# A change to a kernel

A Trainium2 kernel in raw Bass for eight cores. Each change is traced through the code before it is run; then its result is given, and at the end why.

## The inputs

From the reference program:

~~~python
kernel_name = 'mk_macaron_d2_jaxref_1024_4e0655'
~~~

The reference program's inputs, by name, type and shape, before any split over the cores:

~~~text
L0_attn_x: float32 [8, 4096, 1024]
L0_attn_c_attn_w: float32 [3072, 1024]
L0_attn_c_attn_b: float32 [3072]
L0_attn_c_proj_w: float32 [1024, 1024]
L0_attn_c_proj_b: float32 [1024]
L0_ffn_W1: float32 [4096, 1024]
L0_ffn_b1: float32 [4096]
L0_ffn_W2: float32 [1024, 4096]
L0_ffn_b2: float32 [1024]
L0_ffn_scale: float32 []
L1_attn_W_in: float32 [1024, 4232]
L1_attn_conv_w: float32 [2176, 16]
L1_attn_conv_b: float32 [2176]
L1_attn_dt_bias: float32 [8]
L1_attn_A_log: float32 [8]
L1_attn_D: float32 [8]
L1_attn_init_states: float32 [8, 256, 64]
L1_attn_norm_w: float32 [2048]
L1_attn_W_out: float32 [2048, 1024]
L1_attn_W_nl: float32 [1024, 1024]
L1_attn_b_nl: float32 [1024]
L1_ffn_w_freq_real: float32 [1024, 1024]
L1_ffn_w_freq_imag: float32 [1024, 1024]
L1_ffn_bias: float32 [1024]
~~~

## The kernel

This version passes the check below. Parts that the changes do not touch are left out, as marked.

~~~python
from contextlib import ExitStack, contextmanager
import numpy as np
import ml_dtypes
import concourse.bass as bass
import concourse.mybir as mybir
from concourse.bass_utils import run_bass_kernel_spmd
F32 = mybir.dt.float32
BF16 = mybir.dt.bfloat16
AF = mybir.ActivationFunctionType
ALU = mybir.AluOpType
AX = mybir.AxisListType
BF = ml_dtypes.bfloat16
D = 1024
T = 4096
# ... lines 15 to 43 left out
def _all_parts(v):
    v = np.asarray(v, np.float32).reshape(1, -1)
    return np.ascontiguousarray(np.broadcast_to(v, (128, v.shape[1])))
# ... lines 47 to 52 left out
def host_prep(inp):
# ... lines 54 to 59 left out
    sh["scale_pp"] = np.ascontiguousarray(
        np.broadcast_to(np.asarray(inp["L0_ffn_scale"], np.float32), (128, 1)))
# ... lines 62 to 92 left out
class Sig:
    def __init__(self, g, name, *dims, step=1):
        self.sem = g.nc.alloc_semaphore(name=name)
        g.sems.append(self.sem)
        self.dims = dims
        self.step = step
        self.inc = (self.sem, step)
        self.all = (self.sem, step * int(np.prod(dims)))
    def __call__(self, *idx):
        n = 0
        for i, d in zip(idx, self.dims):
            assert 0 <= i < d
            n = n * d + i
        return (self.sem, (n + 1) * self.step)
def dma_sig(g, name, *dims):
    return Sig(g, name, *dims, step=16)
class Globals:
    def __init__(self, nc, es):
        self.nc, self.es = nc, es
        self.dr, self.sb, self.ps = {}, {}, {}
# ... lines 113 to 117 left out
    def din(self, name, shape, dt=F32):
        self.dr[name] = self.nc.dram_tensor(name, list(shape), dt, kind="ExternalInput").ap()
    def dscr(self, name, shape, dt=F32):
        self.dr[name] = self.nc.dram_tensor(name, list(shape), dt, kind="Internal").ap()
    def S(self, name, shape, dt=F32):
        self.sb[name] = self.es.enter_context(
            self.nc.sbuf_tensor("sb_" + name, list(shape), dt))
        return self.sb[name]
# ... lines 126 to 132 left out
def memory(g):
# ... lines 134 to 166 left out
    g.dscr("eo_hbm", [16, 1024], BF16)
# ... lines 168 to 174 left out
    g.S("idb", [128, 128], BF16)
# ... lines 176 to 179 left out
        g.ps[i] = g.es.enter_context(g.nc.psum_tensor(f"p{i}", [128, 512], F32))
def phase_init(g):
    nc, sb = g.nc, g.sb
    ones = Sig(g, "in_ones", 1)
    cvals = [1e-5, -0.5, 0.5, -1.0, 2.0, 1.0, 30.0, 0.0]
    for i, v in enumerate(cvals):
        nc.const_aps.register(F32, v, sb["consts"][:, i:i + 1])
    with nc.Block() as block:
        @block.gpsimd
        def _(h):
            for i, v in enumerate(cvals):
                h.memset(sb["consts"][:, i:i + 1], v)
            h.memset(sb["onesb"][:, :], 1.0)
            h.memset(sb["idb"][:, :], 1.0)
            h.memset(sb["idf"][:, :], 1.0)
            h.memset(sb["maskb"][:, :], 0.0).then_inc(*ones.inc)
            h.wait_ge(*ones(0))
            for n in ("idb", "idf"):
                h.affine_select(sb[n][:, :], sb[n][:, :], pattern=[[1, 128]],
                                compare_op=ALU.is_equal, fill=0.0, base=0, channel_multiplier=-1)
            h.affine_select(sb["maskb"][:, :], sb["maskb"][:, :], pattern=[[-1, 128]],
                            compare_op=ALU.is_ge, fill=-1e30, base=0, channel_multiplier=1)
class RowNorm:
    def __init__(self, g, tag, nt, src=None, slots=2, rs=None, tile=None, ready=None):
        self.g, self.src, self.slots = g, src, slots
        if src is not None:
# ... lines 206 to 210 left out
        self.xn = g.S(tag + "_xn", [128, 2 * 1024], BF16)
# ... lines 212 to 217 left out
        self.normed = Sig(g, tag + "_normed", nt)
        self.turned = Sig(g, tag + "_turned", nt)
        self.copied = Sig(g, tag + "_copied", nt)
# ... lines 221 to 225 left out
        return self.rs[:, q * 2:q * 2 + 1], self.rs[:, q * 2 + 1:q * 2 + 2]
    def load(self, h, t):
        if t >= self.slots:
            h.wait_ge(*self.normed(t - self.slots))
        h.dma_start(out=self.x_of(t), in_=self.src[t * 128:(t + 1) * 128, :]
                    ).then_inc(*self.loaded[t % self.slots].inc)
    def stats(self, h, t):
        q = t % 4
        st, mv = self.st[:, q * 12:q * 12 + 12], self.mv[:, q * 2:q * 2 + 2]
        h.wait_ge(*self.ready(t))
        for k in range(2):
            h.bn_stats(st[:, k * 6:k * 6 + 6],
                       self.x_of(t)[:, k * 512:k * 512 + 512]).then_inc(*self.stats_done.inc)
        h.wait_ge(*self.stats_done(t, 1))
        h.bn_aggr(mv, st).then_inc(*self.stats_done.inc)
    def root(self, h, t):
        q = t % 4
        mv = self.mv[:, q * 2:q * 2 + 2]
        rs, nm = self.rs_of(t)
        h.wait_ge(*self.stats_done(t, 2))
        h.tensor_scalar_add(mv[:, 1:2], mv[:, 1:2], 1e-5).then_inc(*self.rooted.inc)
        h.wait_ge(*self.rooted(t, 0))
        h.tensor_tensor(rs, mv[:, 1:2], self.g.sb["consts"][:, 1:2],
                        op=ALU.pow).then_inc(*self.rooted.inc)
        h.wait_ge(*self.rooted(t, 1))
        h.tensor_scalar(nm, mv[:, 0:1], -1.0, rs, op0=ALU.mult,
                        op1=ALU.mult).then_inc(*self.rooted.inc)
    def normal(self, h, t):
        s = (t % 2) * 1024
        rs, nm = self.rs_of(t)
        h.wait_ge(*self.rooted(t, 2))
        if t >= 2:
            h.wait_ge(*self.turned(t - 2))
        h.activation(out=self.xn[:, s:s + 1024], in_=self.x_of(t), func=AF.Identity,
                     scale=rs, bias=nm).then_inc(*self.normed.inc)
    def turn(self, h, t, bank, banks=2):
        s = (t % 2) * 1024
        pt = self.g.ps[bank][:, :].bitcast(BF16)
        h.wait_ge(*self.normed(t))
        if t >= banks:
            h.wait_ge(*self.copied(t - banks))
        for c in range(8):
            tr = h.transpose(pt[:, c * 128:(c + 1) * 128],
                             self.xn[:, s + c * 128:s + (c + 1) * 128], self.g.sb["idb"][:, :])
        tr.then_inc(*self.turned.inc)
    def copy_in(self, t, bank):
        return self.g.ps[bank][:, :].bitcast(BF16).rearrange("p (c w) -> p c w", c=8)
class Ffn0:
    def __init__(self, g, tag, src, dst):
        self.g, self.src, self.dst = g, src, dst
        self.w1 = g.S(tag + "_w1", [128, 8 * 4096], BF16)
        self.w2 = g.S(tag + "_w2", [128, 32 * 1024], BF16)
        self.ht = g.S(tag + "_ht", [128, 32 * 512], BF16)
        self.xlt = [g.S(tag + f"_xlt{i}", [128, 8 * 512], BF16) for i in range(2)]
        self.ln = RowNorm(g, tag + "_ln", 32, src=src)
        self.xr = g.S(tag + "_xr", [128, 2 * 1024])
        self.erow = g.S(tag + "_erow", [128, 4 * 1024], BF16)
        self.oc = g.S(tag + "_oc", [128, 64])
        self.b1 = g.S(tag + "_b1", [128, 32])
        self.sc = g.S(tag + "_scale", [128, 1])
        self.stage = [self.xr[:, 0:1024], self.xr[:, 1024:2048],
# ... lines 287 to 298 stand in the diff
        self.h_mm = Sig(g, tag + "_h_mm", 8, 32)
        self.h_act = Sig(g, tag + "_h_act", 8, 32)
        self.o_mm = Sig(g, tag + "_o_mm", 8, 4, 2)
        self.o_add = Sig(g, tag + "_o_add", 32, 2)
        self.r_in = [dma_sig(g, tag + f"_res_load{i}", 16) for i in range(2)]
        self.r_bias = Sig(g, tag + "_res_bias", 32)
        self.r_out = [dma_sig(g, tag + f"_res_store{i}", 16) for i in range(2)]
    def chunk(self, n):
        if n < 32:
            i, k = n // 8, n % 8
            return self.g.dr["w1t"][k * 128:(k + 1) * 128, i * 1024:(i + 1) * 1024]
        return self.g.dr["w2t"][(n - 32) * 128:(n - 31) * 128, :]
    def place(self, n):
        if n < 4:
# ... lines 313 to 324 stand in the diff
                h.wait_ge(*self.b2_in(0))
                h.tensor_scalar_mul(self.b2, self.b2, 0.5).then_inc(*self.b2_half.inc)
# ... lines 327 to 333 stand in the diff
        def weights(n):
            if n >= 8:
# ... lines 336 to 381 stand in the diff
        for i in range(2):
# ... lines 383 to 399 stand in the diff
                    mm = h.matmul(ps[n % 4][:, :],
                                  self.w1[:, k * 4096 + ht * 128:k * 4096 + ht * 128 + 128],
                                  xl[:, k * 512:(k + 1) * 512], start=(k == 0), stop=(k == 7))
# ... lines 403 to 408 stand in the diff
                        for half in range(2):
                            mm = h.matmul(ps[self.o_bank(0, i, half)][:, :],
                                          self.ht[:, k * 512 + i * 128:k * 512 + i * 128 + 128],
                                          self.w2[:, k * 1024 + half * 512:
                                                  k * 1024 + half * 512 + 512],
# ... lines 414 to 427 stand in the diff
                            if k >= 28:
                                h.wait_ge(*self.h_act(b, k))
                        mm = h.matmul(ps[4 + half][:, :],
                                      self.ht[:, k * 512 + i * 128:k * 512 + i * 128 + 128],
                                      self.w2[:, k * 1024 + half * 512:k * 1024 + half * 512 + 512],
# ... lines 433 to 445 stand in the diff
                h.wait_ge(*self.o_mm(b - 1, 3, 1))
            for ht in range(32):
                h.wait_ge(*self.h_mm(b, ht))
# ... lines 449 to 455 stand in the diff
        ps, ln = self.g.ps, self.ln
# ... lines 457 to 490 stand in the diff
                    self.erow[:, ip * 1024 + j:(ip + 1) * 1024:4],
                    self.oc[:, c * 8 + 4 + ip:c * 8 + 5 + ip],
# ... lines 493 to 505 stand in the diff
                        xr[:, half * 512:half * 512 + 512], ps[self.o_bank(b, i, half)][:, :], 0.5,
                        xr[:, half * 512:half * 512 + 512],
# ... lines 508 to 517 stand in the diff
            def _(h):
                self.sync(h)
            @block.gpsimd
            def _(h):
                self.gpsimd(h)
            @block.tensor
            def _(h):
                self.tensor(h)
            @block.scalar
            def _(h):
                self.scalar(h)
            @block.vector
            def _(h):
                self.vector(h)
def phase_qkv(g, kt, src):
    nc, sb, dr, ps = g.nc, g.sb, g.dr, g.ps
    wqk = g.S("qkv_wqk", [128, 8 * 2048], BF16)
    wv = g.S("qkv_wv", [128, 8 * 1024], BF16)
    wvn, wpj = kt[:, 0:8192], kt[:, 8192:16384]
    ln = RowNorm(g, "qkv_ln", 32, src=src)
    xlt = [g.S(f"qkv_xlt{i}", [128, 8 * 512], BF16) for i in range(2)]
    cs = g.S("qkv_cs", [128, 2 * 1024], BF16)
    tmp = [g.S(f"qkv_tmp{i}", [128, 512]) for i in range(8)]
    qst = [g.S(f"qkv_q{i}", [128, 8 * 512], BF16) for i in range(2)]
    vst = g.S("qkv_v", [128, 2 * 1024], BF16)
    bqk = g.S("qkv_bqk", [128, 16])
    bv = g.S("qkv_bv", [128, 8])
    bvb = g.S("qkv_bvb", [128, 8 * 128], BF16)
    small = [dma_sig(g, f"qkv_small{i}", 1) for i in range(3)]
    wload = [dma_sig(g, f"qkv_w_load{i}", 1) for i in range(3)]
    bvb_done = Sig(g, "qkv_bvb_done", 8)
    f_mm = Sig(g, "qkv_fold_mm", 8, 2)
    f_act = Sig(g, "qkv_fold_act", 8, 2)
    b_mm = Sig(g, "qkv_bias_mm", 2)
    b_add = Sig(g, "qkv_bias_add", 2)
    cs_in = [dma_sig(g, f"qkv_cs_load{i}", 16) for i in range(2)]
    qk_mm = Sig(g, "qkv_qk_mm", 8, 4, 2)
    rot = Sig(g, "qkv_rot_mul", 64, 4)
    radd = Sig(g, "qkv_rot_add", 64, 2)
    q_out = [dma_sig(g, f"qkv_q_store{i}", 4) for i in range(2)]
    v_mm = Sig(g, "qkv_v_mm", 32, 2)
    v_act = Sig(g, "qkv_v_act", 32, 2)
    v_out = [dma_sig(g, f"qkv_v_store{i}", 16) for i in range(2)]
    with nc.Block() as block:
        @block.gpsimd
        def _(h):
            h.dma_start(out=wvn.rearrange("p (k d) -> p k d", k=8),
                        in_=dr["wv"].rearrange("(k p) d -> p k d", p=128)).then_inc(*wload[0].inc)
            h.dma_start(out=wpj.rearrange("p (k d) -> p k d", k=8),
                        in_=dr["wprojt"].rearrange("(k p) d -> p k d", p=128)
                        ).then_inc(*wload[1].inc)
            h.dma_start(out=wqk[:, :].rearrange("p (k d) -> p k d", k=8),
                        in_=dr["wqkt"].rearrange("(k p) d -> p k d", p=128)
                        ).then_inc(*wload[2].inc)
            for t in range(4):
                ln.root(h, t)
            for b in range(8):
                for i in range(4):
                    for qk in range(2):
                        n = (b * 4 + i) * 2 + qk
                        t4 = [t[:, :].rearrange("p (s w) -> p s w", s=4)
# ... lines 579 to 596 left out
        def _(h):
# ... lines 598 to 605 left out
            for t in range(4):
                ln.load(h, t)
            cos_sin(0)
            cos_sin(1)
            for b in range(8):
                if b < 7:
                    ln.load(h, b * 4 + 4)
                    ln.load(h, b * 4 + 5)
                cos_sin(b * 4 + 2)
                if b < 7:
                    ln.load(h, b * 4 + 6)
                cos_sin(b * 4 + 3)
                if b < 7:
                    ln.load(h, b * 4 + 7)
# ... lines 620 to 634 left out
        def _(h):
            for t in range(4):
                ln.turn(h, t, 6 + t % 2)
# ... lines 638 to 660 left out
            for b in range(8):
                xl = xlt[b % 2]
                h.wait_ge(*ln.copied(b * 4 + 3))
                for i in range(4):
                    for qk in range(2):
# ... lines 666 to 668 left out
                        for part in range(2):
                            m = qk * 8 + i + 4 * part
                            for k in range(8):
                                mm = h.matmul(
                                    ps[qk * 2 + part][:, :],
                                    wqk[:, k * 2048 + m * 128:k * 2048 + m * 128 + 128],
                                    xl[:, k * 512:(k + 1) * 512], start=(k == 0), stop=(k == 7))
                        mm.then_inc(*qk_mm.inc)
                for i in range(4):
                    t = b * 4 + i
                    for half in range(2):
                        if t > 0:
                            h.wait_ge(*v_act(t - 1, half))
                        for k in range(8):
                            mm = h.matmul(ps[4 + half][:, :],
                                          xl[:, k * 512 + i * 128:k * 512 + i * 128 + 128],
# ... lines 685 to 687 left out
                    if b < 7:
                        ln.turn(h, t + 4, 6 + t % 2)
        @block.scalar
        def _(h):
            def copy(t):
                h.wait_ge(*ln.turned(t))
                h.activation(out=xlt[t // 4 % 2][:, :].rearrange("p (c w) -> p c w", c=8)
                             [:, :, t % 4 * 128:t % 4 * 128 + 128],
                             in_=ln.copy_in(t, 6 + t % 2),
                             func=AF.Identity).then_inc(*ln.copied.inc)
            for t in range(4):
                ln.normal(h, t)
                if t > 0:
                    copy(t - 1)
            copy(3)
            for m in range(8):
                for half in range(2):
                    n = m * 2 + half
                    h.wait_ge(*f_mm(m, half))
                    h.activation(out=wv[:, m * 1024 + half * 512:m * 1024 + half * 512 + 512],
                                 in_=ps[n % 4][:, :], func=AF.Identity).then_inc(*f_act.inc)
            for b in range(8):
                if b < 7:
                    for i in range(2):
                        ln.normal(h, b * 4 + 4 + i)
                for i in range(4):
# ... lines 714 to 716 left out
                    for half in range(2):
                        h.wait_ge(*v_mm(t, half))
                        h.activation(out=vst[:, (t % 2) * 1024 + half * 512:
                                             (t % 2) * 1024 + half * 512 + 512],
                                     in_=ps[4 + half][:, :],
                                     func=AF.Identity).then_inc(*v_act.inc)
                    if b < 7:
                        if 1 <= i <= 2:
                            ln.normal(h, b * 4 + 5 + i)
                        copy(t + 4)
        @block.vector
        def _(h):
            for t in range(4):
                ln.stats(h, t)
            h.wait_ge(*small[1](0))
            for k in range(8):
                h.tensor_scalar_mul(bvb[:, k * 128:(k + 1) * 128], sb["onesb"][:, :],
# ... lines 734 to 741 left out
            for b in range(8):
                for i in range(4):
# ... lines 744 to 759 left out
                    if b < 7:
                        ln.stats(h, b * 4 + 4 + i)
def phase_softmax(g, kt, src, dst):
    nc, sb, dr, ps = g.nc, g.sb, g.dr, g.ps
# ... lines 764 to 777 left out
    NB = len(banks)
# ... lines 779 to 805 left out
    copied = Sig(g, "sm_copied", NB)
# ... lines 807 to 812 left out
    o_add = Sig(g, "sm_o_add", NT, 2)
    with nc.Block() as block:
# ... lines 815 to 824 left out
        def _(h):
            for t in range(NT + 2):
                if t < NT:
# ... lines 828 to 833 left out
                    h.dma_start(out=x_of(t), in_=src[t * 128:(t + 1) * 128, :]
                                ).then_inc(*x_in[t % 4].inc)
                if t >= 2:
                    h.wait_ge(*o_add(t - 2, 1))
# ... lines 838 to 842 left out
        def _(h):
            def scores(u):
# ... lines 845 to 847 left out
                for j, n in enumerate(of_unit[u]):
# ... lines 849 to 860 left out
                    if diag:
                        mm = h.matmul(ps[j][:, w - 128:w], sb["idb"][:, :], sb["maskb"][:, :],
                                      start=False, stop=True)
                    mm.then_inc(*s_mm.inc)
            def turn(n):
                u, a, e = banks[n]
                j = n - of_unit[u][0]
                ptp = ps[6 + n % 2][:, :].bitcast(BF16)
                h.wait_ge(*ex(n))
                if n >= 2:
                    h.wait_ge(*copied(n - 2))
                for k in range(e - a):
                    c0 = (u % 2) * 2048 + j * 512 + k * 128
                    tr = h.transpose(ptp[:, k * 128:(k + 1) * 128], p[:, c0:c0 + 128],
                                     sb["idb"][:, :])
                tr.then_inc(*turned.inc)
            def out(n):
                u, a, e = banks[n]
                h.wait_ge(*copied(n))
                h.wait_ge(*v_in[a // 4](0))
                for half in range(2):
                    if n == of_unit[u][0] and u > 0:
                        if two(u - 1) and not second(u - 1):
                            h.wait_ge(*o_cp(units[u - 1][0] - N1, half))
                        else:
                            h.wait_ge(*o_add(units[u - 1][0], half))
# ... lines 887 to 893 left out
            for u in range(NU):
                ns = of_unit[u]
                for n in ns[:2]:
                    turn(n)
                if u + 1 < NU:
                    scores(u + 1)
                for i, n in enumerate(ns):
                    out(n)
                    if i + 2 < len(ns):
                        turn(ns[i + 2])
        @block.scalar
        def _(h):
            for u in range(NU):
# ... lines 907 to 914 left out
                if second(u):
                    h.activation(out=col(u, CR), in_=col(u - 1, UM), func=AF.Exp,
                                 bias=col(u, NM)).then_inc(*cr.inc)
                    for half in range(2):
# ... lines 919 to 921 left out
                        h.activation(out=o0[:, half * 512:half * 512 + 512], in_=ps[4 + half][:, :],
                                     func=AF.Identity).then_inc(*o_cp.inc)
        @block.vector
        def _(h):
# ... lines 926 to 940 left out
            def copy(n):
                w = (banks[n][2] - banks[n][1]) * 128
                h.wait_ge(*turned(n))
                if n >= 2:
                    h.wait_ge(*o_mm(n - 2, 1))
                h.tensor_copy(pt[:, (n % 2) * 512:(n % 2) * 512 + w],
                              ps[6 + n % 2][:, :].bitcast(BF16)[:, 0:w]).then_inc(*copied.inc)
            def finish(u):
# ... lines 949 to 954 left out
                if tq > 0:
                    h.wait_ge(*o_add(tq - 1, 1))
# ... lines 957 to 981 left out
                for half in range(2):
                    h.wait_ge(*o_mm(ns[-1], half))
                    xh = x_of(tq)[:, half * 512:half * 512 + 512]
                    h.scalar_tensor_tensor(xh, ps[4 + half][:, :], col(u, RS), xh,
                                           op0=ALU.mult, op1=ALU.add).then_inc(*o_add.inc)
            maxes(0)
            for u in range(NU):
                ns = of_unit[u]
                for n in ns[:2]:
                    copy(n)
                if u + 1 < NU:
                    maxes(u + 1)
                for n in ns[2:]:
                    copy(n)
                finish(u)
def phase_dft(g, mm_):
    nc, dr, ps = g.nc, g.dr, g.ps
# ... lines 999 to 1013 left out
    with nc.Block() as block:
# ... lines 1015 to 1081 left out
        def _(h):
            for m in range(8):
                for half in range(2):
                    h.wait_ge(*u_mm(m, half))
                    c0 = m * 1024 + half * 512
                    h.activation(out=ut[:, c0:c0 + 512], in_=ps[(m * 2 + half) % 4][:, :],
                                 func=AF.Identity).then_inc(*u_cp.inc)
            for m in range(8):
                for half in range(2):
                    h.wait_ge(*m_mm(m, half))
                    c0 = m * 1024 + half * 512
                    h.activation(out=mm_[:, c0:c0 + 512], in_=ps[4 + (m * 2 + half) % 4][:, :],
                                 func=AF.Identity).then_inc(*m_cp.inc)
def phase_spectral(g, m, src, dst, xlt, lnrs, wbc, wx):
    nc, sb, dr, ps = g.nc, g.sb, g.dr, g.ps
    NT, NS = 32, 6
    ln = RowNorm(g, "sp_ln", NT, src=src, slots=NS)
# ... lines 1099 to 1101 left out
    xl1 = [g.S(f"sp_xl{i}", [128, 1024], BF16) for i in range(2)]
# ... lines 1103 to 1109 left out
    xlv = xlt[:, :].rearrange("p (k b r m) -> p k b r m", k=8, b=4, r=8)
# ... lines 1111 to 1122 left out
    with nc.Block() as block:
        @block.sync
        def _(h):
# ... lines 1126 to 1131 left out
            for t in range(2):
                ln.load(h, t)
            h.dma_start(out=hb[:, :], in_=dr["bsp_bc"]).then_inc(*small[0].inc)
            h.dma_start(out=dtb[:, :], in_=dr["dtb_bc"]).then_inc(*small[1].inc)
            for t in range(2, 4):
                ln.load(h, t)
            for t in range(NT + 2):
# ... lines 1139 to 1142 left out
                if t + 4 < NT:
                    if t >= 2:
                        h.wait_ge(*ln2.normed(t - 2))
                        h.wait_ge(*out[(t - 2) % NS]((t - 2) // NS))
                    ln.load(h, t + 4)
# ... lines 1148 to 1161 left out
        def _(h):
            def bias(t):
                h.wait_ge(*ln.normed(t))
# ... lines 1165 to 1191 left out
        def _(h):
# ... lines 1193 to 1214 left out
            ln.turn(h, 0, 6, 1)
            for t in range(NT + 1):
                if t + 1 < NT:
                    ln.turn(h, t + 1, 6, 1)
                if t < NT:
                    h.wait_ge(*ln.copied(t))
                    for half in range(2):
                        if t > 0:
                            h.wait_ge(*add(t - 1, half))
                        for k in range(8):
                            mm = h.matmul(ps[half][:, :], xl1[t % 2][:, k * 128:(k + 1) * 128],
# ... lines 1226 to 1228 left out
                if t > 0:
                    ln2.turn(h, t - 1, 7, 1)
                if t >= 8:
                    if t % 8 == 0:
                        h.wait_ge(*ln2.copied(t - 1))
# ... lines 1234 to 1237 left out
        def _(h):
            def copy(t):
                h.wait_ge(*ln.turned(t))
                if t >= 2:
                    h.wait_ge(*mm_(t - 2, 1))
                h.activation(out=xl1[t % 2][:, :], in_=ps[6][:, :].bitcast(BF16),
                             func=AF.Identity).then_inc(*ln.copied.inc)
# ... lines 1245 to 1253 left out
            ln.normal(h, 0)
            copy(0)
            ln.normal(h, 1)
            for t in range(NT):
                if t + 1 < NT:
                    copy(t + 1)
                if t + 2 < NT:
                    ln.normal(h, t + 2)
                if t >= 8:
                    silu(t - 8)
                ln2.normal(h, t)
# ... lines 1265 to 1267 left out
        def _(h):
            def copy2(t):
                b, i = t // 8, t % 8
                h.wait_ge(*ln2.turned(t))
                h.tensor_copy(xlv[:, :, b, :, i * 16:i * 16 + 16],
                              ln2.copy_in(t, 7).rearrange("p k (m r) -> p k r m", r=8)
                              ).then_inc(*ln2.copied.inc)
# ... lines 1275 to 1280 left out
            for t in range(3):
                ln.stats(h, t)
            for t in range(NT + 1):
                if t < NT:
# ... lines 1285 to 1290 left out
                    ln2.stats(h, t)
                if t > 0:
                    copy2(t - 1)
                if t + 3 < NT:
                    ln.stats(h, t + 3)
# ... lines 1296 to 1299 left out
def phase_conv(g, xlt, wbc, wx, dtraw):
    nc, sb, dr, ps = g.nc, g.sb, g.dr, g.ps
# ... lines 1302 to 1313 left out
    xlv = xlt[:, :].rearrange("p (k b r m) -> p k b r m", k=8, b=4, r=8)
# ... lines 1315 to 1336 left out
    with nc.Block() as block:
# ... lines 1338 to 1374 left out
        def _(h):
# ... lines 1376 to 1387 left out
            def turn(u, k):
                i, b = units[u]
                n = t_no[u, k]
                pt = ps[2 + n % 2][:, :].bitcast(BF16)
                if k == 0:
                    h.wait_ge(*in_cp(u, 7))
                if n >= 2:
                    h.wait_ge(*tr_cp(n - 2))
                for j in range(8):
                    c0 = (k * 8 + j) * 128
                    tr = h.transpose(pt[:, j * 128:(j + 1) * 128], xp[u % 2][:, c0:c0 + 128],
                                     sb["idb"][:, :])
                tr.then_inc(*tr_mm.inc)
# ... lines 1401 to 1418 left out
            def rest(u, r):
                nt, nq = wide(units[u][0]) // 128, wide(units[u][0]) // 64
                if r < nt:
                    turn(u, r)
# ... lines 1423 to 1432 left out
        def _(h):
# ... lines 1434 to 1447 left out
            def copy(u, r):
                i, b = units[u]
                w = wide(i)
                if r == 0 and u >= 2:
                    h.wait_ge(*tr_mm(t_no[u - 2, w_last(u - 2)]))
                h.wait_ge(*in_mm(u, r))
                h.activation(out=xp[u % 2][:, 0:8 * w].rearrange("p (g r c) -> p g r c", r=8, c=16)
                             [:, :, r, :],
                             in_=ps[(u * 8 + r) % 2][:, 0:w].rearrange("p (g c) -> p g c", c=16),
                             func=AF.Identity).then_inc(*in_cp.inc)
            def w_last(u):
                return wide(units[u][0]) // 128 - 1
            for u in range(NU + 1):
                nq = wide(units[u - 1][0]) // 64
                for r in range(8):
                    if u < NU:
                        copy(u, r)
# ... lines 1465 to 1471 left out
        def _(h):
            def build(i, k):
# ... lines 1474 to 1477 left out
                h.tensor_tensor(bv.rearrange("p (n r c) -> p n r c", r=8, c=16),
                                wk[:, gr * 24:(gr + 8) * 24].rearrange("p (n r) -> p n r", r=8)
                                .unsqueeze(3).broadcast_to([128, 24, 8, 16]),
                                delta[:, :].unsqueeze(1).unsqueeze(1).broadcast_to([128, 24, 8, 16]),
# ... lines 1482 to 1493 left out
            def bias(u, q):
# ... lines 1495 to 1500 left out
                h.tensor_tensor(tmp[n % 2][:, :].rearrange("p (g r c) -> p g r c", g=4, r=8),
                                ps[4 + n % 3][:, :].rearrange("p (g r c) -> p g r c", g=4, r=8),
                                cb[:, c0:c0 + 64].rearrange("p (g c) -> p g c", g=4).unsqueeze(2)
                                .broadcast_to([128, 4, 8, 16]), op=ALU.add).then_inc(*c_b.inc)
            h.reduce_sum(delta[:, :], sb["idf"][:, :].rearrange("p (r c) -> p c r", r=8),
# ... lines 1506 to 1511 left out
            for u, (i, b) in enumerate(units):
# ... lines 1513 to 1521 left out
                elif 0 < i < 4:
                    build(i + 1, b)
def phase_ssd(g, src, dst, lnrs, dtraw):
    nc, sb, dr, ps = g.nc, g.sb, g.dr, g.ps
    NC, NI, NX = 32, 38, 5
# ... lines 1527 to 1561 left out
    xr = g.S("sd_x", [128, NX * 1024])
    bnl = g.S("sd_bnl", [128, 1024])
    hb = g.S("sd_hb", [128, 1024])
    xl = g.S("sd_xl", [128, 2 * 1024], BF16)
# ... lines 1566 to 1571 left out
    def x_of(k):
        return xr[:, (k % NX) * 1024:(k % NX) * 1024 + 1024]
# ... lines 1574 to 1616 left out
    ln = RowNorm(g, "sd_ln", NC, tile=x_of, ready=lambda t: x_add(t, 1))
# ... lines 1618 to 1634 left out
    before = {u: freed[uses[i - 2][0]](*uses[i - 2][1:]) for i, u in enumerate(uses) if i >= 2}
    emptied = {"xt": lambda k, i: ln.copied(k), "gt": gt_cp, "tt": lambda k, i: tt_cp(k)}
    round_before = {u: emptied[rounds[i - 1][0]](*rounds[i - 1][1:])
                    for i, u in enumerate(rounds) if i >= 1}
    with nc.Block() as block:
        @block.sync
        def _(h):
# ... lines 1642 to 1660 left out
            for n in range(NI):
# ... lines 1662 to 1679 left out
                if 0 <= n - 2 < NC:
# ... lines 1681 to 1685 left out
                    h.dma_start(out=x_of(k), in_=src[k * 128:(k + 1) * 128, :]
# ... lines 1687 to 1694 left out
        def _(h):
            def make_m(n):
# ... lines 1697 to 1700 left out
                h.tensor_tensor(heads(mg), heads(ee),
                                gm[:, :].unsqueeze(1).broadcast_to([128, 8, 128]),
# ... lines 1703 to 1737 left out
            h.tensor_tensor(heads(idd), sb["idf"][:, :].unsqueeze(1).broadcast_to([128, 8, 128]),
                            dd.unsqueeze(2).broadcast_to([128, 8, 128]),
# ... lines 1740 to 1746 left out
            for n in range(NI):
# ... lines 1748 to 1754 left out
                if 0 <= k < NC:
                    h.wait_ge(*ln.normed(k))
# ... lines 1757 to 1787 left out
                if n < NC:
# ... lines 1789 to 1793 left out
                    h.tensor_tensor(rt[:, n:n + 1], q, sb["consts"][:, 1:2],
                                    op=ALU.pow).then_inc(*root.inc)
        @block.tensor
        def _(h):
# ... lines 1798 to 1805 left out
            def turn_bc(n):
# ... lines 1807 to 1811 left out
                h.transpose(pt[0:64, 256:384], xs[:, x0:x0 + 64], sb["idb"][:, :])
                h.transpose(pt[:, 384:512], xs[:, x0 + 64:x0 + 192], sb["idb"][:, :])
                h.transpose(pt[0:32, 512:640], parts[:, n * 64:n * 64 + 32], sb["idb"][:, :])
                h.transpose(pt[0:32, 640:768], parts[:, n * 64 + 32:n * 64 + 64],
                            sb["idb"][:, :]).then_inc(*bc_mm.inc)
# ... lines 1817 to 1828 left out
            def exponent(n):
                h.wait_ge(*el_done(n, 1))
                for k in range(2):
# ... lines 1832 to 1838 left out
                    mm = h.matmul(p[:, :], sb["idb"][:, :], neg[:, :], start=False, stop=True)
# ... lines 1840 to 1867 left out
            def turn_g(n, k):
                pt = turn_round(("gt", n, k))
                h.wait_ge(*gate(n, 3))
                for c in range(8):
                    c0 = (n % 2) * 2048 + (k * 8 + c) * 128
                    tr = h.transpose(pt[:, c * 128:(c + 1) * 128], gy[:, c0:c0 + 128],
                                     sb["idb"][:, :])
# ... lines 1875 to 1887 left out
            def turn_t(n):
                pt = turn_round(("tt", n, 0))
                h.wait_ge(*t_done(n, 1))
                for c in range(8):
                    c0 = (n % 2) * 1024 + c * 128
                    tr = h.transpose(pt[:, c * 128:(c + 1) * 128], tk[:, c0:c0 + 128],
                                     sb["idb"][:, :])
# ... lines 1895 to 1906 left out
            def spectral(n, half):
                p = bank(("f", n, half))
                h.wait_ge(*ln.copied(n))
                if n == 0:
                    h.wait_ge(*wm_in(0))
                for c in range(8):
                    c0 = (n % 2) * 1024 + c * 128
                    mm = h.matmul(p[:, :], xl[:, c0:c0 + 128],
# ... lines 1915 to 1929 left out
            for n in range(NI):
# ... lines 1931 to 1937 left out
                if xt:
                    turn_round(("xt", n - 5, 0))
                    ln.turn(h, n - 5, 2, 1)
# ... lines 1941 to 1972 left out
        def _(h):
# ... lines 1974 to 1987 left out
            def state(n, q):
# ... lines 1989 to 1991 left out
                h.activation(out=st[:, q * 512:(q + 1) * 512], in_=hs[:, q * 512:(q + 1) * 512],
                             func=AF.Identity).then_inc(*s_hi.inc)
            def turned(n, k):
# ... lines 1995 to 1998 left out
                h.activation(out=gt[:, c0:c0 + 1024], in_=ps[2][:, :].bitcast(BF16),
                             func=AF.Identity).then_inc(*gt_cp.inc)
# ... lines 2001 to 2031 left out
            for n in range(NI):
                if n + 1 < NC:
                    exp_l(n + 1)
                if 0 <= n - 5 < NC:
# ... lines 2036 to 2039 left out
                    h.activation(out=xl[:, (k % 2) * 1024:(k % 2) * 1024 + 1024],
                                 in_=ps[2][:, :].bitcast(BF16),
                                 func=AF.Identity).then_inc(*ln.copied.inc)
# ... lines 2043 to 2064 left out
                if 0 <= n - 4 < NC:
                    ln.normal(h, n - 4)
                if n < 2:
                    for w in range(n * 8, n * 8 + 8):
                        h.wait_ge(*wo_in[w % NX](w // NX))
                        h.activation(out=wo[:, w * 1024:(w + 1) * 1024], in_=x_of(w),
                                     func=AF.Identity, scale=nw[:, w:w + 1]).then_inc(*wo_fold.inc)
        @block.vector
        def _(h):
# ... lines 2074 to 2083 left out
            def make_ce(n):
# ... lines 2085 to 2088 left out
                h.tensor_tensor(heads(ce, n % 2), heads(el),
                                ctd[:, :].unsqueeze(1).broadcast_to([128, 8, 128]),
                                op=ALU.mult).then_inc(*ce_done.inc)
            def make_bw(n):
# ... lines 2093 to 2096 left out
                for k in range(2):
                    i = h.tensor_tensor(heads(bw, n % 2)[:, :, k * 64:(k + 1) * 64],
                                        xs[:, b0:b0 + 64].unsqueeze(1).broadcast_to([128, 8, 64]),
                                        wv[:, n * 8:n * 8 + 8].unsqueeze(2).broadcast_to([128, 8, 64]),
# ... lines 2101 to 2142 left out
            def residual(k, half):
                h.wait_ge(*x_pre(k))
                h.wait_ge(*n_mm(k, half))
                xh = x_of(k)[:, half * 512:half * 512 + 512]
                h.scalar_tensor_tensor(xh, ps[bank_of["nl", k, half]][:, :],
                                       lnrs[:, 2 * k + 1:2 * k + 2], xh, op0=ALU.add,
                                       op1=ALU.add).then_inc(*x_add.inc)
# ... lines 2150 to 2173 left out
            h.scalar_tensor_tensor(scr[3].rearrange("p (c h) -> p c h", h=8),
                                   scr[2].rearrange("p (c h) -> p c h", h=8), -1.0,
                                   ea.unsqueeze(1).broadcast_to([128, 32, 8]), op0=ALU.mult,
# ... lines 2177 to 2193 left out
            for n in range(NI):
# ... lines 2195 to 2224 left out
                if nl:
                    residual(n - 3, 0)
                    residual(n - 3, 1)
                    ln.stats(h, n - 3)
def build_program():
    nc = bass.Bass("TRN2", target_bir_lowering=False, dynamic_dma_scratch_size=16384)
    with ExitStack() as es:
# ... lines 2232 to 2239 left out
        with g.room():
            kt = g.S("kt", [128, 8 * T], BF16)
            g.S("attn_b", [128, 1024])
            g.attn_b = g.sb["attn_b"]
# ... lines 2244 to 2252 left out
        with g.room():
            lnrs = g.S("mamba_rs", [128, 64])
            dtraw = g.S("mamba_dt", [128, 256])
            with g.room():
                xlt = g.S("mamba_xlt", [128, 8 * T], BF16)
                wbc = g.S("mamba_wbc", [128, 8 * 128], BF16)
                wx = [g.S(f"mamba_wx{i}", [128, 8 * 512], BF16) for i in range(2)]
                with g.room():
# ... lines 2261 to 2264 left out
                    phase_spectral(g, m, xa, xb, xlt, lnrs, wbc, wx)
                    g.retire()
                with g.room():
                    phase_conv(g, xlt, wbc, wx, dtraw)
# ... lines 2269 to 2283 left out
~~~

## The check

Each version is built for the chip and then run in the instruction-level simulator with its race detector on. The run must end, and the outputs must be finite and agree with the reference within bounds. A version can fail by a data race, a semaphore race, a deadlock, NaN or inf, wrong values, a read of memory that it has not written, or a refusal by the build. The simulator fills memory that was never written with NaN and refuses most reads of bytes that still belong to an earlier tile.

## Change 1, to the kernel above

~~~diff
--- before.py
+++ after.py
@@ -287,12 +287,18 @@
                       self.xlt[1][:, 0:2048].bitcast(F32), self.xlt[1][:, 2048:4096].bitcast(F32)]
         self.early = [self.ht[:, (4 + i) * 2048:(5 + i) * 2048].bitcast(F32) for i in range(4)]
         self.b2 = self.erow[:, 0:2048].bitcast(F32)
+        self.sel = self.w2[:, 27 * 1024:27 * 1024 + 512]
+        self.xl1 = self.w2[:, 28 * 1024:32 * 1024]
         self.small = [dma_sig(g, tag + f"_small{i}", 1) for i in range(2)]
         self.staged = [dma_sig(g, tag + f"_staged{i}", 15) for i in range(4)]
         self.staged_early = [dma_sig(g, tag + f"_staged_early{i}", 1) for i in range(4)]
         self.folded = Sig(g, tag + "_folded", 64)
         self.eo_out = dma_sig(g, tag + "_eo_store", 1)
-        self.e_in = [dma_sig(g, tag + f"_even_load{i}", 1) for i in range(2)]
+        self.e_in = dma_sig(g, tag + "_even_load", 1)
+        self.sel_made = Sig(g, tag + "_sel", 1)
+        self.e_mm = Sig(g, tag + "_even_mm", 8)
+        self.e_cp = [Sig(g, tag + f"_even_copy{i}", 4) for i in range(2)]
+        self.xl1_in = dma_sig(g, tag + "_block1_move", 1)
         self.oc_done = Sig(g, tag + "_odd_cols", 1)
         self.b2_in = dma_sig(g, tag + "_b2_load", 1)
         self.b2_half = Sig(g, tag + "_b2_half", 1)
@@ -313,12 +319,26 @@
             return self.early[n], self.staged_early[n], 0
         return self.stage[n % 4], self.staged[n % 4], n // 4 - 1
     def o_bank(self, b, i, half):
-        return (4 + i * 2 + half) % 8 if b == 0 else 4 + half
+        return i * 2 + half if b == 0 else 4 + half
+    def xl_of(self, b):
+        return self.xlt[0] if b == 0 else self.xlt[(b + 1) % 2]
+    def even_copy(self, h, i, half):
+        n = i * 2 + half
+        h.wait_ge(*self.e_mm(n))
+        to = self.erow[:, i * 1024 + half * 512:i * 1024 + half * 512 + 512]
+        if half == 0:
+            h.activation(out=to, in_=self.g.ps[n % 6][:, :],
+                         func=AF.Identity).then_inc(*self.e_cp[0].inc)
+        else:
+            h.tensor_copy(to, self.g.ps[n % 6][:, :]).then_inc(*self.e_cp[1].inc)
     def gpsimd(self, h):
-        for t in range(4):
+        h.tensor_copy(self.sel.rearrange("p (v w) -> p v w", v=4),
+                      self.g.sb["idb"][:, 1:9:2].unsqueeze(2).broadcast_to([128, 4, 128])
+                      ).then_inc(*self.sel_made.inc)
+        for t in range(8):
             self.ln.root(h, t)
         for b in range(8):
-            if b < 7:
+            if 0 < b < 7:
                 for i in range(4):
                     self.ln.root(h, b * 4 + 4 + i)
             if b == 0:
@@ -327,7 +347,10 @@
                 h.wait_ge(*self.b2_half(0))
             for t in range(b * 4, b * 4 + 4):
                 xr = self.xr[:, (t % 2) * 1024:(t % 2) * 1024 + 1024]
-                h.wait_ge(*self.r_in[t % 2](t // 2))
+                if b == 0:
+                    h.wait_ge(*self.o_add(t, 1))
+                else:
+                    h.wait_ge(*self.r_in[t % 2](t // 2))
                 h.tensor_tensor(xr, xr, self.b2, op=ALU.add).then_inc(*self.r_bias.inc)
     def sync(self, h):
         dr, ln = self.g.dr, self.ln
@@ -336,46 +359,57 @@
                 h.wait_ge(*self.folded(n - 4))
             to, sig, _ = self.place(n)
             h.dma_start(out=to, in_=self.chunk(n)).then_inc(*sig.inc)
-        def evens(i):
-            h.dma_start(out=self.erow[:, :].rearrange("p (v d) -> p v d", v=4),
-                        in_=dr["eo_hbm"][8 * i:8 * i + 8:2, :].partition_broadcast(128)
-                        ).then_inc(*self.e_in[i].inc)
+        def residual(t):
+            if t >= 2:
+                h.wait_ge(*self.r_out[t % 2](t // 2 - 1))
+            h.dma_start(out=self.xr[:, (t % 2) * 1024:(t % 2) * 1024 + 1024],
+                        in_=self.src[t * 128:(t + 1) * 128, :]).then_inc(*self.r_in[t % 2].inc)
         ln.load(h, 0)
         ln.load(h, 1)
         h.dma_start(out=self.b1[:, :], in_=dr["b1_pp"]).then_inc(*self.small[0].inc)
         h.dma_start(out=self.sc[:, :], in_=dr["scale_pp"]).then_inc(*self.small[1].inc)
-        for n in range(8):
+        for n in range(6):
             weights(n)
-        h.wait_ge(*ln.normed(0))
-        h.dma_start(out=dr["eo_hbm"], in_=ln.xn[1:17, 0:1024]).then_inc(*self.eo_out.inc)
-        h.wait_ge(*self.eo_out(0))
-        evens(0)
         ln.load(h, 2)
         ln.load(h, 3)
-        for n in range(8, 64):
+        h.dma_start(out=dr["eo_hbm"], in_=ln.xn[1:17, 0:1024]).then_inc(*self.eo_out.inc)
+        for n in range(6, 64):
             weights(n)
+            if n in (12, 16, 20, 24):
+                ln.load(h, 1 + n // 4)
             if n == 35:
-                evens(1)
+                h.wait_ge(*self.eo_out(0))
+                h.dma_start(out=self.erow[:, :].rearrange("p (v d) -> p v d", v=4),
+                            in_=dr["eo_hbm"][8:16:2, :].partition_broadcast(128)
+                            ).then_inc(*self.e_in.inc)
+            if n == 41:
+                h.wait_ge(*self.h_mm(0, 31))
+                for t in range(4, 8):
+                    h.wait_ge(*ln.copied(t))
+                h.dma_start(out=self.xlt[0][:, :], in_=self.xl1).then_inc(*self.xl1_in.inc)
+        h.wait_ge(*self.folded(60))
+        residual(0)
+        h.wait_ge(*self.folded(61))
+        residual(1)
         h.wait_ge(*self.folded(63))
         h.dma_start(out=self.b2, in_=dr["b2_bc"]).then_inc(*self.b2_in.inc)
         for b in range(8):
-            if b < 7:
+            if 0 < b < 7:
                 for i in range(2):
                     ln.load(h, b * 4 + 4 + i)
             for k in range(5):
                 t = b * 4 + k
-                if k < 4:
-                    if t >= 2:
-                        h.wait_ge(*self.r_out[t % 2](t // 2 - 1))
-                    h.dma_start(out=self.xr[:, (t % 2) * 1024:(t % 2) * 1024 + 1024],
-                                in_=self.src[t * 128:(t + 1) * 128, :]
-                                ).then_inc(*self.r_in[t % 2].inc)
-                if k == 1 and b < 7:
+                if k < 4 and t >= 2:
+                    residual(t)
+                if k == 1 and 0 < b < 7:
                     ln.load(h, b * 4 + 6)
                     ln.load(h, b * 4 + 7)
                 if k > 0:
                     t -= 1
-                    h.wait_ge(*self.o_add(t, 1))
+                    if b == 0:
+                        h.wait_ge(*self.r_bias(t))
+                    else:
+                        h.wait_ge(*self.o_add(t, 1))
                     h.dma_start(out=self.dst[t * 128:(t + 1) * 128, :],
                                 in_=self.xr[:, (t % 2) * 1024:(t % 2) * 1024 + 1024]
                                 ).then_inc(*self.r_out[t % 2].inc)
@@ -383,17 +417,34 @@
             h.wait_ge(*self.r_out[i].all)
     def tensor(self, h):
         ps, ln = self.g.ps, self.ln
-        for t in range(4):
+        ln.turn(h, 0, 6)
+        h.wait_ge(*self.sel_made(0))
+        for i in range(4):
+            for half in range(2):
+                n = i * 2 + half
+                if n >= 6:
+                    h.wait_ge(*self.e_cp[half](0))
+                h.matmul(ps[n % 6][:, :], self.sel[:, i * 128:(i + 1) * 128],
+                         ln.xn[:, half * 512:half * 512 + 512],
+                         start=True, stop=True).then_inc(*self.e_mm.inc)
+        for t in range(1, 4):
             ln.turn(h, t, 6 + t % 2)
         for b in range(8):
-            xl = self.xlt[b % 2]
-            h.wait_ge(*ln.copied(b * 4 + 3))
+            xl = self.xl_of(b)
+            if b == 1:
+                h.wait_ge(*self.xl1_in(0))
+            else:
+                h.wait_ge(*ln.copied(b * 4 + 3))
             for ht in range(32):
                 n = b * 32 + ht
                 if n >= 4:
                     h.wait_ge(*self.h_act((n - 4) // 32, (n - 4) % 32))
+                if b == 0 and ht < 2:
+                    h.wait_ge(*self.e_cp[ht](3))
+                if b == 0 and ht >= 12 and ht % 4 == 0 and ht < 28:
+                    ln.turn(h, 1 + ht // 4, 6 + (1 + ht // 4) % 2)
                 if b == 1 and ht < 4:
-                    h.wait_ge(*self.o_add(2 + ht // 2, ht % 2))
+                    h.wait_ge(*self.o_add(ht // 2, ht % 2))
                 for k in range(8):
                     if b == 0 and ht % 8 == 0:
                         h.wait_ge(*self.folded(ht + k))
@@ -403,6 +454,7 @@
                 mm.then_inc(*self.h_mm.inc)
             if b == 0:
                 h.wait_ge(*self.h_act(0, 31))
+                h.wait_ge(*ln.copied(7))
                 for k in range(32):
                     h.wait_ge(*self.folded(32 + k))
                     for i in range(4):
@@ -414,14 +466,12 @@
                                           start=(k == 0), stop=(k == 31))
                             if k == 31:
                                 mm.then_inc(*self.o_mm.inc)
-                for i in range(4):
-                    if i == 0:
-                        h.wait_ge(*self.o_add(1, 1))
-                    ln.turn(h, 4 + i, 6 + i % 2)
                 continue
             for i in range(4):
                 for half in range(2):
-                    if b * 4 + i > 4:
+                    if b * 4 + i == 4:
+                        h.wait_ge(*self.o_add(2, half))
+                    else:
                         h.wait_ge(*self.o_add(b * 4 + i - 1, half))
                     for k in range(32):
                         if i + half == 0:
@@ -433,13 +483,19 @@
                                       start=(k == 0), stop=(k == 31))
                     mm.then_inc(*self.o_mm.inc)
                 if b < 7:
+                    if b == 1 and i == 0:
+                        h.wait_ge(*self.o_add(3, 1))
                     ln.turn(h, b * 4 + 4 + i, 6 + i % 2)
     def scalar(self, h):
         ps, ln = self.g.ps, self.ln
-        for t in range(4):
-            if t == 2:
-                h.wait_ge(*self.eo_out(0))
-            ln.normal(h, t)
+        ln.normal(h, 0)
+        ln.normal(h, 1)
+        for i in range(4):
+            self.even_copy(h, i, 0)
+        h.wait_ge(*self.e_mm(7))
+        h.wait_ge(*self.eo_out(0))
+        ln.normal(h, 2)
+        ln.normal(h, 3)
         h.wait_ge(*self.small[0](0))
         for b in range(8):
             if b > 0:
@@ -449,7 +505,9 @@
                 h.activation(out=self.ht[:, ht * 512:(ht + 1) * 512],
                              in_=ps[(b * 32 + ht) % 4][:, :], func=AF.Gelu,
                              bias=self.b1[:, ht:ht + 1]).then_inc(*self.h_act.inc)
-            if b < 7:
+                if b == 0 and ht >= 9 and ht % 4 == 1 and ht < 25:
+                    ln.normal(h, 2 + ht // 4)
+            if 0 < b < 7:
                 for i in range(4):
                     ln.normal(h, b * 4 + 4 + i)
     def vector(self, h):
@@ -457,34 +515,46 @@
         def copy(t):
             b, i = t // 4, t % 4
             h.wait_ge(*ln.turned(t))
-            h.tensor_copy(self.xlt[b % 2][:, :].rearrange("p (c w) -> p c w", c=8)
-                          [:, :, i * 128:(i + 1) * 128],
+            xl = self.xl1 if b == 1 else self.xl_of(b)[:, :]
+            h.tensor_copy(xl.rearrange("p (c w) -> p c w", c=8)[:, :, i * 128:(i + 1) * 128],
                           ln.copy_in(t, 6 + t % 2)).then_inc(*ln.copied.inc)
-        for t in range(4):
-            ln.stats(h, t)
+        ln.stats(h, 0)
+        ln.stats(h, 1)
         copy(0)
         h.wait_ge(*self.small[1](0))
         h.wait_ge(*ln.copied(0))
         h.tensor_scalar_mul(self.oc[:, :].rearrange("p (c v) -> p c v", c=8),
                             self.xlt[0][:, :].rearrange("p (c w) -> p c w", c=8)[:, :, 2:18:2],
                             self.sc[:, 0:1]).then_inc(*self.oc_done.inc)
-        for t in range(1, 4):
-            copy(t)
+        for i in range(4):
+            self.even_copy(h, i, 1)
+        copy(1)
+        ln.stats(h, 2)
+        ln.stats(h, 3)
         h.wait_ge(*self.oc_done(0))
-        h.wait_ge(*self.e_in[0](0))
+        h.wait_ge(*self.e_cp[0](3))
+        h.wait_ge(*self.e_cp[1](3))
         for n in range(32):
             i, k = n // 8, n % 8
+            if n in (1, 2):
+                copy(n + 1)
+            if n in (12, 16, 20, 24):
+                ln.stats(h, 1 + n // 4)
+            if n in (15, 19, 23, 27):
+                copy((n + 1) // 4)
             at, sig, c = self.place(n)
             h.wait_ge(*sig(c))
             h.scalar_tensor_tensor(
                 self.w1[:, k * 4096 + i * 1024:k * 4096 + i * 1024 + 1024],
                 self.erow[:, i * 1024:(i + 1) * 1024], self.oc[:, k * 8 + i:k * 8 + i + 1],
                 at, op0=ALU.mult, op1=ALU.add).then_inc(*self.folded.inc)
-        h.wait_ge(*self.e_in[1](0))
+        h.wait_ge(*self.e_in(0))
         for n in range(32):
             j, c = n // 8, n % 8
             at, sig, k = self.place(32 + n)
             h.wait_ge(*sig(k))
+            if n == 28:
+                h.wait_ge(*self.xl1_in(0))
             for ip in range(4):
                 f = h.scalar_tensor_tensor(
                     self.w2[:, n * 1024 + ip * 256:n * 1024 + ip * 256 + 256],
@@ -493,13 +563,16 @@
                     at[:, ip * 256:ip * 256 + 256], op0=ALU.mult, op1=ALU.add)
             f.then_inc(*self.folded.inc)
         for b in range(8):
-            if b < 7:
+            if 0 < b < 7:
                 for i in range(4):
                     ln.stats(h, b * 4 + 4 + i)
             for i in range(4):
                 t = b * 4 + i
                 xr = self.xr[:, (t % 2) * 1024:(t % 2) * 1024 + 1024]
-                h.wait_ge(*self.r_bias(t))
+                if b == 0:
+                    h.wait_ge(*self.r_in[t % 2](t // 2))
+                else:
+                    h.wait_ge(*self.r_bias(t))
                 for half in range(2):
                     h.wait_ge(*self.o_mm(b, i, half))
                     h.scalar_tensor_tensor(
@@ -508,10 +581,6 @@
                         op0=ALU.mult, op1=ALU.add).then_inc(*self.o_add.inc)
                 if 0 < b < 7:
                     copy(t + 4)
-                elif b == 0 and i > 0:
-                    copy(t + 3)
-            if b == 0:
-                copy(7)
     def run(self):
         with self.g.nc.Block() as block:
             @block.sync
~~~

### Trace

1. Diff inventory, in order.
 - Init: `sel` = w2 columns 27648..28159 and `xl1` = w2 columns 28672..32767. `e_in` shrinks to one signal. New: `sel_made`, `e_mm` (8), `e_cp[2]` (4 each), `xl1_in`.
 - `o_bank` for b 0 becomes `i * 2 + half` (banks 0..7). `xl_of` and `even_copy` are added.
 - gpsimd: builds `sel`, roots 0..7 up front; the b 0 bias now waits `o_add`.
 - sync: no `evens(0)`. Loads 4..7 sit inside the weight loop at n 12, 16, 20, 24. The xl1 move follows n 41, and `residual` replaces inline loads.
 - tensor: selection matmuls on banks n % 6. `turn` 4..7 sits inside the b 0 `ht` loop; waits for b 0 and b 1 change.
 - scalar: even copies, then `normal` 4..7 inside the b 0 `ht` loop.
 - vector: even copies, and `stats`/`copy` 4..7 inside the w1 fold loop. The xl1 wait comes at w2 fold 28, and the b 0 add order changes.

2. Selection values. `sel[p, v, w] = idb[p, 1+2v]`, so `lhsT.T @ rhs` gives row 1+2v of `xn` on all 128 partitions. The removed DMA read eo_hbm rows 0, 2, 4, 6, which are xn rows 1, 3, 5, 7. The values match, with a single 1.0 per sum. Each output is 512 fp32, one bank, and the SBUF operands are bf16. `sel_made` orders the Pool write before the matmuls, and `turn(0)` waits `normed(0)` ahead of them.

3. Does removing `h.wait_ge(*ln.normed(0))` expose the eo_hbm store? `ln.load(h, 2)` now precedes it on the queue and waits `normed(0)`; `load(3)` waits `normed(1)`. The store is issued after both. `xn` slot 0 is rewritten by `normal(2)`, which follows `h.wait_ge(*self.e_mm(7))` and `h.wait_ge(*self.eo_out(0))`, so both readers have finished.

4. PSUM banks of the selection. n = 0..5 take banks 0..5; n = 6, 7 reuse banks 0, 1 after `e_cp[half](0)`. The first h matmuls wait `e_cp[0](3)` at ht 0 and `e_cp[1](3)` at ht 1, so banks 0..3 are drained. Turns use 6 and 7, and `ln.copied(7)` precedes the b 0 output matmuls that write them. This part is ordered.

5. erow. Vector waits both `e_cp[*](3)` before the first fold. The later `e_in` DMA is issued after `weights(35)`, which waits `folded(31)`, so no w1 fold still reads erow.

6. Statistics slots for 4..7. `stats(4)` reuses slot 0 of st and mv. It waits `loaded(4)`, and load 4 waits `normed(2)`, which needs `rooted(2, 2)`, a count covering root 0. The rewrite is held back.

7. First folds on vector. Before the fold loop come `copy(1)`, `stats(2)`, `stats(3)`. At n = 1 and n = 2 come `copy(2)` and `copy(3)`. Those need `turned(2)` and `turned(3)`, produced by turns that precede the b loop, from `normal(2)` and `normal(3)`, which precede scalar's b loop. No fold is needed for either, so they complete. Tensor then passes `copied(3)`, and ht 0..7 need `folded(0)`..`folded(7)`.

8. Middle trip, tensor side. At ht = 8, `if b == 0 and ht % 8 == 0: h.wait_ge(*self.folded(ht + k))` runs for k = 0..7, so the last wait is `folded(15)`, value 16. That matches the layout: fold n writes columns `i * 1024` with i = n // 8, and ht 8..15 use i = 1, folds 8..15. Then ht 9, 10, 11 run, and at ht = 12 comes `ln.turn(h, 1 + ht // 4, ...)` = `turn(4)`. The PE queue is in program order, so `turn(4)` lies behind the `folded(15)` wait.

9. Middle trip, scalar side. `normal(4)` runs when `ht >= 9 and ht % 4 == 1`: at ht = 9, 2 + 9 // 4 = 4, after the activation of ht 9. That activation waits `h_mm(0, 9)`, so `normal(4)` also needs 16 folds. ScalarE is strict FIFO, so it cannot slip forward.

10. Middle trip, vector side. The fold body has `if n in (15, 19, 23, 27): copy((n + 1) // 4)` ahead of its fold. At n = 15 this is `copy(4)`, ahead of that trip's `scalar_tensor_tensor(...).then_inc(*self.folded.inc)`. `copy(4)` starts with `h.wait_ge(*ln.turned(t))`, t = 4. By then folds 0..14 have been issued, so `folded` can reach only 15.

11. Is there another source for either count? `folded` is incremented only by the w1 folds and, later in the same vector stream, by the w2 folds. `turned(4)` is value 5; turns 0..3 give 4 and the fifth is at ht 12. Could `turn(4)` be reached with ht 8 unfinished? No, since all eight k waits belong to ht 8's own matmuls. The cycle is therefore: vector waits `turned` >= 5; tensor waits `folded` >= 16 at ht 8, k 7; scalar waits `h_mm` for ht 8. Nothing outside breaks it, because sync only moves data and will stall on folds too: `weights(19)` waits `folded(15)`.

12. Does the stats placement meet anything sooner? `stats(4)` at n = 12 waits load 4, issued after `weights(12)`, which needs `folded(8)`, already available; load 4 needs only `normed(2)`. Vector gets past it and reaches n = 15.

13. Remaining places, briefly. `xl1` in w2 is protected by the `xl1_in` wait before fold 60, and `sel` is overwritten by fold 59, after the selection copies. The move into `xlt[0]` waits `h_mm(0, 31)` and copied 4..7. `residual(0)` and `residual(1)` wait `folded(60)` and `folded(61)`, the last users of those xr stages. These hold, but lie beyond the stall.

14. Weighing. Everything before the sixteenth fold is ordered. The wait cycle of steps 8 to 11 does not depend on timing: the counts 15 against 16 and 4 against 5 are fixed by program order. The forecast is a deadlock in the first block of this FFN, with vector, tensor and scalar waiting on one another.

Verdict before the run: it deadlocks (chance of passing: 3 in 100).

### Result

The version deadlocked.

~~~text
DeadlockException: Deadlock detected!
simulate(): machine quiescent with 5 timeline(s) still parked — deadlock:
  Core 0: DVE waits for PE, PE waits for DVE.
  Core 0: DVE is stuck at I-6228 (EventSemaphore, just before kernel.py:519): f0a_ln_turned (Sem105) is 4 and must be >= 5. PE I-863 (Matmult, kernel.py:268) would add 1, but comes 39 instructions after I-824, where PE is stuck; 27 more instructions would add to it.
  Core 0: PE is stuck at I-824 (EventSemaphore, just before kernel.py:451): f0a_folded (Sem117) is 15 and must be >= 16. DVE I-6231 (TensorScalarPtr, kernel.py:547) would add 1, but comes 3 instructions after I-6228, where DVE is stuck; 48 more instructions would add to it.
  Core 0: ACT is stuck at I-5562 (EventSemaphore, just before kernel.py:505): f0a_h_mm (Sem128) is 8 and must be >= 9. PE I-825 (Matmult, kernel.py:451) would add 1, but comes 1 instruction after I-824, where PE is stuck; 247 more instructions would add to it.
  Core 0: SP is stuck at I-135 (EventSemaphore, just before kernel.py:361): f0a_folded (Sem117) is 15 and must be >= 16. DVE I-6231 (TensorScalarPtr, kernel.py:547) would add 1, but comes 3 instructions after I-6228, where DVE is stuck; 48 more instructions would add to it.
  Core 0: PL is stuck at I-450 (EventSemaphore, just before kernel.py:246): f0a_ln_stats (Sem102) is 15 and must be >= 18. DVE I-6233 (BNStats, kernel.py:237) would add 1, but comes 5 instructions after I-6228, where DVE is stuck; 80 more instructions would add to it.
~~~

## Trying a fix

Steps 8 to 11 found it: `f0a_ln_turned` 4 against 5 is DVE's `copy(4)` at n = 15; `f0a_folded` 15 against 16 is PE at ht 8. `copy(6)` at n = 23 repeats it: `turn(6)` needs `folded(23)`. Both copies must follow those folds.

~~~diff
--- before.py
+++ after.py
@@ -541,5 +541,5 @@
             if n in (12, 16, 20, 24):
                 ln.stats(h, 1 + n // 4)
-            if n in (15, 19, 23, 27):
+            if n in (16, 19, 24, 27):
                 copy((n + 1) // 4)
             at, sig, c = self.place(n)
~~~

`copy(4)` now follows fold 15 and `copy(6)` fold 23; `(n + 1) // 4` still gives 4, 5, 6, 7. `copy(5)` and `copy(7)` may stay: their turns at ht 16 and 24 precede the next fold waits. `stats(5)` and `stats(7)` now come first in trips 16 and 24, and their loads need only `normed(3)` and `normed(5)`. The remaining risk is a race or wrong value beyond the old stall; the bank and buffer handovers there look ordered. Chance of passing: 88 in 100.

The patched version passed the check.

The pass confirms that the wait cycle is gone and shows no second fault; the patched version was not run on a chip. The patch cures the fault and gives up no part of the change: `copy(4)` and `copy(6)` each move one fold later. No run tried 16 or 24 alone. The forecast's "need only `normed(3)` and `normed(5)`" is false: sync also waits `folded(12)` and `folded(20)` before those loads. No other copy needs mending.

## Why change 1 failed

The deciding rule comes from the code: a wait may not stand ahead of an increment that it indirectly needs. Before the change, copies 4 to 7 followed all 64 folds in the vector stream, so no fold waited behind them. A chip would be harmed too (not run): the Trainium skill's page "Debugging Trainium Hangs" names unsatisfiable semaphore waits as a cause of hangs.

The trace in hindsight. The forecast was right, and by the true cause: steps 8 and 10 decided it. The message also bears out the stall of sync at `weights(19)` and step 12's claim that `stats(4)` gets past, since `f0a_ln_stats` is 15, five tiles of three.

Step 14 is false in "vector, tensor and scalar waiting on one another", and step 11 likewise in listing scalar's wait as part of the cycle: the message's ring is DVE and PE alone; ACT waits on PE, and neither stuck wait is on ACT. Step 6's "It waits `loaded(4)`" rests on left-out lines that set `ready`. The trace did not see the same trap at `copy(6)`. The regions of step 13 were not reached in the failing run; the patched version went through them and passed.

To carry over. When work is interleaved into two engines' loops that wait on each other's counts, write down, for each inserted wait, the highest count of the waiting engine that the producer must see first, directly or through another engine, and compare it with what the waiting engine has issued before that wait; check every inserted index, not only the first.
